# A change to a kernel

A Trainium2 kernel in Tile for eight cores. Each change is traced through the code before it is run; then its result is given, and at the end why.

## The inputs

From the reference program:

~~~python
kernel_name = 'mk_adj_ffn_d1_adj_r2_7227b1'
~~~

The reference program's inputs, by name, type and shape, before any split over the cores:

~~~text
x: bfloat16 [1354, 256]
adj: bfloat16 [1354, 1354]
L0_gnn_Wq: bfloat16 [256, 256]
L0_gnn_bq: bfloat16 [256]
L0_gnn_Wk: bfloat16 [256, 256]
L0_gnn_bk: bfloat16 [256]
L0_gnn_Wv: bfloat16 [256, 256]
L0_gnn_bv: bfloat16 [256]
L0_ffn_router_w: bfloat16 [256, 8]
L0_ffn_router_b: bfloat16 [8]
L0_ffn_w1: bfloat16 [8, 256, 512]
L0_ffn_b1: bfloat16 [8, 512]
L0_ffn_wg: bfloat16 [8, 512, 512]
L0_ffn_bg: bfloat16 [8, 512]
L0_ffn_wv: bfloat16 [8, 512, 512]
L0_ffn_bv: bfloat16 [8, 512]
L0_ffn_w2: bfloat16 [8, 512, 256]
L0_ffn_b2: bfloat16 [8, 256]
~~~

## The kernel

This version passes the check below. Lines that stand in the diff are not repeated here, as marked.

~~~python
# ... lines 1 to 10 stand in the diff
N = 1354
# ... lines 12 to 26 stand in the diff
        s["L0_ffn_" + k] = (ALL8, None, None)
    for k in ("b1", "bg", "bv"):
        s["L0_ffn_" + k] = (ALL8, None)
    return s
# ... lines 31 to 42 stand in the diff
    xk = sb.tile([128, 11, D], BF, name="xk")
    xo = sb.tile([QP, 2, D], BF, name="xo")
    wq = sb.tile([128, 2, D], BF, name="wq")
    wk = sb.tile([128, 2, D], BF, name="wk")
# ... lines 47 to 210 stand in the diff
            S[qi][c] = s
            nc.tensor.matmul(s[:, :cw], lhsT=id2b[:QP, :QP], rhs=adj[:, qi, c0:c0 + cw], start=True, stop=False)
            for k in range(2):
                nc.tensor.matmul(s[:, :cw], lhsT=tT[:, k, qi * QP:(qi + 1) * QP], rhs=xT[:, k, c0:c0 + cw], start=False, stop=(k == 1))
            nc.vector.reduce_max(out=mx[:, qi, c:c + 1], in_=s[:, :cw], axis=AX.X)
# ... lines 216 to 350 stand in the diff
~~~

## The check

Each version is built for the chip and then run in the instruction-level simulator with its race detector on. The run must end, and the outputs must be finite and agree with the reference within bounds. A version can fail by a data race, a semaphore race, a deadlock, NaN or inf, wrong values, a read of memory that it has not written, or a refusal by the build. The simulator fills memory that was never written with NaN and refuses most reads of bytes that still belong to an earlier tile. Tile gives a tile its slot at its first write; tiles of one tag take their slots in the order in which the code first writes them, while other ready work may be reordered; a deadlock over slots is found when the kernel is built. The race detector takes semaphore waits and drains, with what follows from them, as order. Queue order serves between TensorE's matmuls and transposes, except in the row-tile case below; on another engine it does not order a compute instruction's write after an earlier compute instruction's read, whatever the distance. It also counts as data races, when nothing orders them, two engines on one PSUM bank and 32-partition quadrant, reads included; two matmuls from different row tiles of one tiling mode into one bank and quadrant; and two Pool instructions in which different Q7 cores both read or both write the same 16 partitions, the cores being counted from each operand's start partition. A wait on an engine's compute instruction covers its earlier compute instructions. Most reads of SBUF or PSUM bytes last written under another tensor's name are refused, padding included.

## Change 1, to the kernel above

~~~diff
--- before.py
+++ after.py
@@ -1,10 +1,9 @@
 import concourse.bass as bass
-import concourse.tile as tile
 from concourse import mybir
-from concourse.masks import make_identity
 BF = mybir.dt.bfloat16
 F16 = mybir.dt.float16
 F32 = mybir.dt.float32
+U32 = mybir.dt.uint32
 ALU = mybir.AluOpType
 ACT = mybir.ActivationFunctionType
 AX = mybir.AxisListType
@@ -12,15 +11,14 @@
 D = 256
 H = 512
 E = 8
-STEP = 169
-QP = 86
-QO = (0, 85)
+QP = 85
 NQ = 2 * QP
 KT = [(i * 128, min(128, N - i * 128)) for i in range(11)]
 CH = [(0, 512), (512, 512), (1024, 330)]
 KG = ((0, 4), (4, 8), (8, 11))
 ALL8 = ("core_a", "core_b", "hbm")
 FP = 1024 + 16
+LAG = 4
 def input_shard_spec():
     s = {}
     for k in ("w1", "wg", "wv"):
@@ -31,12 +29,13 @@
 def kernel(tc, ins, outs):
     nc = tc.nc
     groups = [list(range(8))]
-    with tc.sbuf_pool(name="sb", bufs=1) as sb, tc.psum_pool(name="ps", bufs=6) as pp, tc.psum_pool(name="py", bufs=1) as py:
+    with tc.sbuf_pool(name="sb", bufs=1) as sb, tc.psum_pool(name="ps", bufs=8) as pp:
         fall = [sb.tile([128, 8, FP], BF, name=f"fall{h}") for h in range(2)]
         finr = sb.tile([QP, 8, 2 * D], BF, name="finr")
         with tc.collective(replica_groups=groups, shared_outs=[fall[0][:], fall[1][:], finr[:]], sems=3) as cc:
-            body(nc, tc, cc, sb, pp, py, fall, finr, ins, outs)
-def body(nc, tc, cc, sb, pp, py, fall, finr, ins, outs):
+            with tc.manual_schedule():
+                body(nc, tc, cc, sb, pp, fall, finr, ins, outs)
+def body(nc, tc, cc, sb, pp, fall, finr, ins, outs):
     def psum(shape, dt, name):
         return pp.tile(shape, dt, name=name, tag="ps")
     x = ins["x"]
@@ -47,164 +46,239 @@
     wv_a = sb.tile([128, 2, D], BF, name="wva")
     adj = sb.tile([QP, 2, N], BF, name="adj")
     w1 = sb.tile([128, 2, H], BF, name="w1")
-    wg = sb.tile([128, 4, H], BF, name="wg")
-    wv = sb.tile([128, 4, H], BF, name="wv")
+    wg = [sb.tile([128, 4, D], BF, name=f"wg{h}") for h in range(2)]
+    wv = [sb.tile([128, 4, D], BF, name=f"wv{h}") for h in range(2)]
     w2 = sb.tile([128, 2, E, 2, D], BF, name="w2")
     rw = sb.tile([128, 2, E], BF, name="rw")
     rb = sb.tile([1, E], BF, name="rb")
     b2 = sb.tile([E, D], BF, name="b2")
     bvr = sb.tile([1, D], BF, name="bvr")
     brow = sb.tile([14, 128], BF, name="brow")
-    start = nc.gpsimd.snap(nc.gpsimd.partition_id() * STEP)
-    for qi in range(2):
-        nc.gpsimd.dma_start(out=xo[:, qi, :], in_=x[bass.ds(start + QO[qi], QP), :])
+    id32 = sb.tile([128, 128], F32, name="id32")
+    id16 = sb.tile([128, 128], F16, name="id16")
+    idb = sb.tile([128, 128], BF, name="idb")
+    id2b = sb.tile([128, 128], BF, name="id2b")
+    ones_b = sb.tile([1, 128], BF, name="ones_b")
+    ones_f = sb.tile([1, 128], F32, name="ones_f")
+    eps = sb.tile([128, 1], F32, name="eps")
+    mvo = sb.tile([QP, 2, 2], F32, name="mvo")
+    rso = sb.tile([QP, 2], F32, name="rso")
+    xqh = sb.tile([QP, 2, D], F16, name="xqh")
+    xqT = sb.tile([128, 2, NQ], F16, name="xqT")
+    m16 = sb.tile([128, 2, D], F16, name="m16")
+    bT = sb.tile([128, 14], BF, name="bT")
+    bqk = sb.tile([128, 2], F32, name="bqk")
+    tT = sb.tile([128, 2, NQ], F16, name="tT")
+    mvk = sb.tile([128, 11, 2], F32, name="mvk")
+    rsk = sb.tile([128, 11], F32, name="rsk")
+    nbk = sb.tile([128, 11], F32, name="nbk")
+    xh = sb.tile([128, 11, D], F16, name="xh")
+    xT = sb.tile([128, 2, N], F16, name="xT")
+    w1T = sb.tile([128, 4, D], BF, name="w1T")
+    fsend = [sb.tile([128, FP], BF, name=f"fsend{h}") for h in range(2)]
+    wvT = sb.tile([128, 2, D], F16, name="wvT")
+    xbv = sb.tile([QP, 2, D], F32, name="xbv")
+    rwf = sb.tile([128, 2, E], F32, name="rwf")
+    rbf = sb.tile([1, E], F32, name="rbf")
+    mx = sb.tile([QP, 2, 3], F32, name="mx")
+    nmx = sb.tile([QP, 2], F32, name="nmx")
+    zc = sb.tile([QP, 2, 3], F32, name="zc")
+    rz = sb.tile([QP, 2], F32, name="rz")
+    P = [sb.tile([QP, N], F16, name=f"P{qi}") for qi in range(2)]
+    PT = [sb.tile([128, 11, QP], F16, name=f"PT{qi}") for qi in range(2)]
+    OT = [sb.tile([128, 2, QP], F16, name=f"OT{qi}") for qi in range(2)]
+    x1 = sb.tile([QP, 2, D], F32, name="x1")
+    x2 = sb.tile([QP, 2, D], F32, name="x2")
+    x2Tb = sb.tile([128, 2, NQ], BF, name="x2Tb")
+    x2Tf = sb.tile([128, 2, NQ], F32, name="x2Tf")
+    mv2 = sb.tile([QP, 2, 2], F32, name="mv2")
+    rs2 = sb.tile([QP, 2], F32, name="rs2")
+    g16 = sb.tile([QP, 2, E], F16, name="g16")
+    gT = sb.tile([E, NQ], F16, name="gT")
+    gbc = sb.tile([128, E, NQ], BF, name="gbc")
+    a0 = sb.tile([128, 32, NQ], BF, name="a0")
+    a1 = sb.tile([128, 32, NQ], BF, name="a1")
     for (i0, i1) in ((0, 4), (4, 8), (8, 10)):
         nc.sync.dma_start(out=xk[:, i0:i1, :], in_=x[i0 * 128:i1 * 128, :].rearrange("(n p) d -> p n d", p=128))
     nc.sync.dma_start(out=xk[:74, 10, :], in_=x[1280:N, :])
     nc.scalar.dma_start(out=wq[:], in_=ins["L0_gnn_Wq"].rearrange("(k p) d -> p k d", p=128))
     nc.scalar.dma_start(out=wk[:], in_=ins["L0_gnn_Wk"].rearrange("(k p) d -> p k d", p=128))
+    nc.scalar.preload_act_table_set("natural_log_exp_and_others")
+    pid = nc.gpsimd.partition_id()
+    start = nc.gpsimd.snap(nc.s_assert_within(pid * NQ - ((pid + 1) // 8) * (8 * NQ - N), 0, N - NQ))
+    nc.gpsimd.dma_start(out=xo[:], in_=x[bass.ds(start, NQ), :].rearrange("(q p) d -> p q d", q=2))
     nc.sync.dma_start(out=w1[:], in_=ins["L0_ffn_w1"][0].rearrange("(k p) f -> p k f", p=128))
-    nc.sync.dma_start(out=wg[:], in_=ins["L0_ffn_wg"][0].rearrange("(k p) f -> p k f", p=128))
-    nc.sync.dma_start(out=wv[:], in_=ins["L0_ffn_wv"][0].rearrange("(k p) f -> p k f", p=128))
-    nc.gpsimd.dma_start(out=brow[0:2, :], in_=ins["L0_gnn_bq"].rearrange("(k p) -> k p", p=128))
+    wsrc = {k: ins["L0_ffn_" + k][0].rearrange("(k p) (h f) -> h p k f", p=128, h=2) for k in ("wg", "wv")}
+    nc.sync.dma_start(out=brow[0:2, :], in_=ins["L0_gnn_bq"].rearrange("(k p) -> k p", p=128))
+    nc.sync.dma_start(out=wg[0][:], in_=wsrc["wg"][0])
+    nc.sync.dma_start(out=wv[0][:], in_=wsrc["wv"][0])
     for j, k in enumerate(("b1", "bg", "bv")):
-        nc.gpsimd.dma_start(out=brow[2 + 4 * j:6 + 4 * j, :], in_=ins["L0_ffn_" + k].rearrange("a (k p) -> (a k) p", p=128))
-    for qi in range(2):
-        nc.gpsimd.dma_start(out=adj[:, qi, :], in_=ins["adj"][bass.ds(start + QO[qi], QP), :])
+        nc.sync.dma_start(out=brow[2 + 4 * j:6 + 4 * j, :], in_=ins["L0_ffn_" + k].rearrange("a (k p) -> (a k) p", p=128))
+    nc.sync.dma_start(out=wg[1][:], in_=wsrc["wg"][1])
+    nc.sync.dma_start(out=wv[1][:], in_=wsrc["wv"][1])
+    nc.gpsimd.memset(id32[:], 0.0)
+    nc.gpsimd.affine_select(out=id32[:], in_=id32[:], compare_op=ALU.not_equal, fill=1.0, base=0, pattern=[[-1, 128]], channel_multiplier=1)
+    nc.gpsimd.tensor_copy(id16[:], id32[:])
+    nc.gpsimd.dma_start(out=adj[:], in_=ins["adj"][bass.ds(start, NQ), :].rearrange("(q p) d -> p q d", q=2))
+    nc.vector.memset(ones_b[:], 1.0)
+    nc.vector.memset(ones_f[:], 1.0)
+    nc.vector.memset(eps[:], 1e-5)
+    nc.vector.memset(mvk[:, 10, :], 1.0)
     nc.sync.dma_start(out=wv_a[:], in_=ins["L0_gnn_Wv"].rearrange("(k p) d -> p k d", p=128))
     nc.sync.dma_start(out=bvr[:], in_=ins["L0_gnn_bv"][:].unsqueeze(0))
     nc.sync.dma_start(out=rw[:], in_=ins["L0_ffn_router_w"].rearrange("(k p) e -> p k e", p=128))
     nc.sync.dma_start(out=rb[:], in_=ins["L0_ffn_router_b"][:].unsqueeze(0))
     nc.sync.dma_start(out=b2[:], in_=ins["L0_ffn_b2"][:, :])
     w2v = ins["L0_ffn_w2"].rearrange("e (h k p) d -> h p e k d", p=128, k=2)
-    for h in range(2):
-        for ft in range(2):
-            nc.sync.dma_start(out=w2[:, h, :, ft, :], in_=w2v[h][:, :, ft, :])
-    id32 = sb.tile([128, 128], F32, name="id32")
-    make_identity(nc, id32[:])
-    id16 = sb.tile([128, 128], F16, name="id16")
-    idb = sb.tile([128, 128], BF, name="idb")
-    id2b = sb.tile([128, 128], BF, name="id2b")
-    nc.gpsimd.tensor_copy(id16[:], id32[:])
-    nc.gpsimd.tensor_copy(idb[:], id32[:])
-    nc.gpsimd.tensor_scalar(out=id2b[:], in0=id32[:], scalar1=2.0, scalar2=0.0, op0=ALU.mult, op1=ALU.add)
-    ones_b = sb.tile([1, 128], BF, name="ones_b")
-    nc.vector.memset(ones_b[:], 1.0)
-    ones_f = sb.tile([1, 128], F32, name="ones_f")
-    nc.vector.memset(ones_f[:], 1.0)
-    eps = sb.tile([128, 1], F32, name="eps")
-    nc.vector.memset(eps[:], 1e-5)
-    nc.scalar.preload_act_table_set("natural_log_exp_and_others")
+    for ft in range(2):
+        nc.sync.dma_start(out=w2[:, 0, :, ft, :], in_=w2v[0][:, :, ft, :])
     def rstd(out, var):
         p = out.shape[0]
         nc.scalar.activation(out, var, ACT.Ln, bias=eps[:p, :])
         nc.scalar.activation(out, out, ACT.Exp, scale=-0.5)
-    mvo = sb.tile([QP, 2, 2], F32, name="mvo")
-    rso = sb.tile([QP, 2], F32, name="rso")
-    xqh = sb.tile([QP, 2, D], F16, name="xqh")
-    xqT = sb.tile([128, 2, NQ], F16, name="xqT")
-    ps_q = psum([128, 2, NQ], F16, "ps_q")
-    for qi in range(2):
-        st = sb.tile([128, 6], F32, name="st_o", tag="st", bufs=6)
-        nc.vector.bn_stats(out=st[:QP, :], in_=xo[:, qi, :])
-        nc.vector.bn_aggr(out=mvo[:, qi, :], in_=st[:QP, :])
-    rstd(rso[:], mvo[:, :, 1])
-    for qi in range(2):
-        nc.vector.tensor_scalar(out=xqh[:, qi, :], in0=xo[:, qi, :], scalar1=mvo[:, qi, 0:1], scalar2=rso[:, qi:qi + 1], op0=ALU.subtract, op1=ALU.mult)
+    def bn(out, src):
+        p = src.shape[0]
+        st = sb.tile([128, 6], F32, name="st", tag="st", bufs=8)
+        nc.vector.bn_stats(out=st[:p, :], in_=src)
+        nc.vector.bn_aggr(out=out, in_=st[:p, :])
+    def key_stats(i):
+        p = KT[i][1]
+        bn(mvk[:p, i, :], xk[:p, i, :])
+    def key_stats_act(i):
+        p = KT[i][1]
+        scr = sb.tile([128, D], BF, name="scr", tag="scr", bufs=2)
+        nc.scalar.activation(scr[:p, :], xk[:p, i, :], ACT.Copy, scale=1.0 / D, accum_out=mvk[:p, i, 0:1])
+        nc.scalar.activation(scr[:p, :], xk[:p, i, :], ACT.Square, scale=1.0 / 16.0, accum_out=mvk[:p, i, 1:2])
+    def key_fix(i):
+        p = KT[i][1]
+        nc.vector.scalar_tensor_tensor(out=nbk[:p, i:i + 1], in0=mvk[:p, i, 0:1], scalar=-1.0, in1=mvk[:p, i, 0:1], op0=ALU.mult, op1=ALU.mult)
+        nc.vector.tensor_tensor(out=mvk[:p, i, 1:2], in0=mvk[:p, i, 1:2], in1=nbk[:p, i:i + 1], op=ALU.add)
+    def key_nb(g):
+        i0, i1 = KG[g]
+        nc.vector.scalar_tensor_tensor(out=nbk[:, i0:i1], in0=mvk[:, i0:i1, 0], scalar=-1.0, in1=rsk[:, i0:i1], op0=ALU.mult, op1=ALU.mult)
+    def key_norm(i, eng):
+        p = KT[i][1]
+        eng.tensor_scalar(out=xh[:p, i, :], in0=xk[:p, i, :], scalar1=rsk[:p, i:i + 1], scalar2=nbk[:p, i:i + 1], op0=ALU.mult, op1=ALU.add)
+    def key_rstd(g):
+        i0, i1 = KG[g]
+        rstd(rsk[:, i0:i1], mvk[:, i0:i1, 1])
+    ps_x = [None] * 3
+    def key_tr(i):
+        g = i // 4
+        k0, p = KT[i]
+        if ps_x[g] is None:
+            ps_x[g] = psum([128, 2, 512], F16, f"ps_x{g}")
         for k in range(2):
-            nc.tensor.transpose(ps_q[:, k, qi * QP:(qi + 1) * QP], xqh[:, qi, k * 128:(k + 1) * 128], id16[:QP, :QP])
+            nc.tensor.transpose(ps_x[g][:, k, k0 - g * 512:k0 - g * 512 + p], xh[:p, i, k * 128:(k + 1) * 128], id16[:p, :p])
+    def key_evac(g):
+        c0, cw = CH[g]
+        nc.scalar.copy(xT[:, :, c0:c0 + cw], ps_x[g][:, :, :cw])
     ps_m = psum([128, 2, D], F32, "ps_m")
     for dh in range(2):
         for ok in range(2):
             nc.tensor.matmul(ps_m[:, dh, :], lhsT=wq[:, ok, dh * 128:(dh + 1) * 128], rhs=wk[:, ok, :], start=(ok == 0), stop=(ok == 1))
-    m16 = sb.tile([128, 2, D], F16, name="m16")
+    for i in (0, 1, 2):
+        key_stats(i)
+    key_stats_act(3)
+    key_fix(3)
+    key_rstd(0)
+    for i in (4, 5):
+        key_stats(i)
+    key_nb(0)
+    key_norm(0, nc.vector)
+    key_norm(1, nc.gpsimd)
+    key_stats(6)
+    key_stats_act(7)
+    key_norm(2, nc.vector)
+    key_norm(3, nc.gpsimd)
+    nc.gpsimd.tensor_copy(idb[:], id32[:])
     nc.scalar.activation(m16[:], ps_m[:], ACT.Copy, scale=1.0 / 16.0)
+    for qi in range(2):
+        bn(mvo[:, qi, :], xo[:, qi, :])
+    key_fix(7)
+    rstd(rso[:], mvo[:, :, 1])
+    key_rstd(1)
+    for i in (8, 9):
+        key_stats(i)
+    for i in range(4):
+        key_tr(i)
+    for qi in range(2):
+        nc.vector.tensor_scalar(out=xqh[:, qi, :], in0=xo[:, qi, :], scalar1=mvo[:, qi, 0:1], scalar2=rso[:, qi:qi + 1], op0=ALU.subtract, op1=ALU.mult)
+    key_nb(1)
+    key_norm(4, nc.vector)
+    key_norm(5, nc.gpsimd)
+    key_stats(10)
+    key_norm(6, nc.vector)
+    key_norm(7, nc.gpsimd)
+    key_evac(0)
+    key_rstd(2)
+    ps_q = psum([128, 2, 2, QP + 1], F16, "ps_q")
+    for qi in range(2):
+        for k in range(2):
+            nc.tensor.transpose(ps_q[:, k, qi, :QP], xqh[:, qi, k * 128:(k + 1) * 128], id16[:QP, :QP])
+    nc.vector.tensor_copy(xqT[:].rearrange("p k (q t) -> p k q t", q=2), ps_q[:, :, :, :QP])
     ps_b = psum([128, 14], BF, "ps_b")
     nc.tensor.transpose(ps_b[:], brow[:], idb[:14, :14])
-    bT = sb.tile([128, 14], BF, name="bT")
     nc.scalar.copy(bT[:], ps_b[:])
+    ps_t = psum([128, 2, NQ], F32, "ps_t")
+    for dh in range(2):
+        for dk in range(2):
+            nc.tensor.matmul(ps_t[:, dh, :], lhsT=m16[:, dk, dh * 128:(dh + 1) * 128], rhs=xqT[:, dk, :], start=(dk == 0), stop=(dk == 1))
     ps_bq = psum([128, 2], F32, "ps_bq")
     for dh in range(2):
         for ok in range(2):
             nc.tensor.matmul(ps_bq[:, dh:dh + 1], lhsT=wk[:, ok, dh * 128:(dh + 1) * 128], rhs=bT[:, ok:ok + 1], start=(ok == 0), stop=(ok == 1))
-    bqk = sb.tile([128, 2], F32, name="bqk")
     nc.scalar.activation(bqk[:], ps_bq[:], ACT.Copy, scale=1.0 / 16.0)
-    nc.vector.tensor_copy(xqT[:], ps_q[:])
-    ps_t = psum([128, 2, NQ], F32, "ps_t")
-    for dh in range(2):
-        for dk in range(2):
-            nc.tensor.matmul(ps_t[:, dh, :], lhsT=m16[:, dk, dh * 128:(dh + 1) * 128], rhs=xqT[:, dk, :], start=(dk == 0), stop=(dk == 1))
-    tT = sb.tile([128, 2, NQ], F16, name="tT")
     for dh in range(2):
         nc.scalar.activation(tT[:, dh, :], ps_t[:, dh, :], ACT.Identity, bias=bqk[:, dh:dh + 1])
-    mvk = sb.tile([128, 11, 2], F32, name="mvk")
-    rsk = sb.tile([128, 11], F32, name="rsk")
-    nbk = sb.tile([128, 11], F32, name="nbk")
-    nc.vector.memset(mvk[:, 10, :], 1.0)
-    xh = sb.tile([128, 11, D], F16, name="xh")
-    xT = sb.tile([128, 2, N], F16, name="xT")
-    scr = sb.tile([128, D], BF, name="scr", tag="scr", bufs=2)
-    for gi, (i0, i1) in enumerate(KG):
-        for i in range(i0, i1):
-            k0, p = KT[i]
-            if i % 4 == 3:
-                nc.scalar.activation(scr[:p, :], xk[:p, i, :], ACT.Copy, scale=1.0 / D, accum_out=mvk[:p, i, 0:1])
-                nc.scalar.activation(scr[:p, :], xk[:p, i, :], ACT.Square, scale=1.0 / 16.0, accum_out=mvk[:p, i, 1:2])
-                nc.vector.scalar_tensor_tensor(out=nbk[:p, i:i + 1], in0=mvk[:p, i, 0:1], scalar=-1.0, in1=mvk[:p, i, 0:1], op0=ALU.mult, op1=ALU.mult)
-                nc.vector.tensor_tensor(out=mvk[:p, i, 1:2], in0=mvk[:p, i, 1:2], in1=nbk[:p, i:i + 1], op=ALU.add)
-            else:
-                st = sb.tile([128, 6], F32, name="st_k", tag="st", bufs=6)
-                nc.vector.bn_stats(out=st[:p, :], in_=xk[:p, i, :])
-                nc.vector.bn_aggr(out=mvk[:p, i, :], in_=st[:p, :])
-        rstd(rsk[:, i0:i1], mvk[:, i0:i1, 1])
-        nc.vector.scalar_tensor_tensor(out=nbk[:, i0:i1], in0=mvk[:, i0:i1, 0], scalar=-1.0, in1=rsk[:, i0:i1], op0=ALU.mult, op1=ALU.mult)
-        ps_x = psum([128, 2, 512], F16, "ps_x")
-        for i in range(i0, i1):
-            k0, p = KT[i]
-            if i % 2 == 0:
-                nc.vector.tensor_scalar(out=xh[:p, i, :], in0=xk[:p, i, :], scalar1=rsk[:p, i:i + 1], scalar2=nbk[:p, i:i + 1], op0=ALU.mult, op1=ALU.add)
-            else:
-                nc.gpsimd.tensor_scalar(out=xh[:p, i, :], in0=xk[:p, i, :], scalar1=rsk[:p, i:i + 1], scalar2=nbk[:p, i:i + 1], op0=ALU.mult, op1=ALU.add)
-            for k in range(2):
-                nc.tensor.transpose(ps_x[:, k, k0 - i0 * 128:k0 - i0 * 128 + p], xh[:p, i, k * 128:(k + 1) * 128], id16[:p, :p])
-        c0, cw = CH[gi]
-        nc.scalar.copy(xT[:, :, c0:c0 + cw], ps_x[:, :, :cw])
-    fsend = [sb.tile([128, FP], BF, name=f"fsend{h}") for h in range(2)]
     ps_w1 = psum([128, 4, D], BF, "ps_w1")
     for dk in range(2):
         for hk in range(4):
             nc.tensor.transpose(ps_w1[:, hk, dk * 128:(dk + 1) * 128], w1[:, dk, hk * 128:(hk + 1) * 128], idb[:])
-    w1T = sb.tile([128, 4, D], BF, name="w1T")
-    nc.scalar.copy(w1T[:], ps_w1[:])
-    ps_bf = psum([128, 8], F32, "ps_bf")
-    for h in range(2):
+    nc.vector.tensor_copy(w1T[:, 0:2, :], ps_w1[:, 0:2, :])
+    nc.scalar.copy(w1T[:, 2:4, :], ps_w1[:, 2:4, :])
+    for i in range(4, 8):
+        key_tr(i)
+    key_nb(2)
+    key_norm(8, nc.vector)
+    key_norm(9, nc.gpsimd)
+    key_norm(10, nc.vector)
+    key_evac(1)
+    nc.gpsimd.tensor_scalar(out=id2b[:], in0=id32[:], scalar1=2.0, scalar2=0.0, op0=ALU.mult, op1=ALU.add)
+    ps_bf = psum([128, 2, 4], F32, "ps_bf")
+    def fuse_bias(h):
         for j, w in enumerate((wg, wv)):
             for f2 in range(2):
-                ft = 2 * h + f2
-                col = 4 * h + 2 * j + f2
+                col = 2 * j + f2
                 for hk in range(4):
-                    nc.tensor.matmul(ps_bf[:, col:col + 1], lhsT=w[:, hk, ft * 128:(ft + 1) * 128], rhs=bT[:, 2 + hk:3 + hk], start=(hk == 0), stop=(hk == 3))
-    for h in range(2):
+                    nc.tensor.matmul(ps_bf[:, h, col:col + 1], lhsT=w[h][:, hk, f2 * 128:(f2 + 1) * 128], rhs=bT[:, 2 + hk:3 + hk], start=(hk == 0), stop=(hk == 3))
         bo = fsend[h][:, 1024:].bitcast(F32)
         for j in range(2):
-            nc.vector.tensor_tensor(out=bo[:, 2 * j:2 * j + 2], in0=ps_bf[:, 4 * h + 2 * j:4 * h + 2 * j + 2], in1=bT[:, 6 + 4 * j + 2 * h:8 + 4 * j + 2 * h], op=ALU.add)
-        nc.vector.memset(bo[:, 4:8], 0.0)
-    def fuse(h):
-        for dk in range(2):
-            ps_f = psum([128, 2, D], F32, "ps_f")
-            for j, w in enumerate((wg, wv)):
-                for hk in range(4):
-                    nc.tensor.matmul(ps_f[:, j, :], lhsT=w1T[:, hk, dk * 128:(dk + 1) * 128], rhs=w[:, hk, h * D:(h + 1) * D], start=(hk == 0), stop=(hk == 3))
-            nc.scalar.copy(fsend[h][:, dk * 512:(dk + 1) * 512], ps_f[:].rearrange("p j f -> p (j f)"))
-        inc = cc.remote_dma_broadcast_einops(fall[h][:].bitcast(mybir.dt.uint32), fsend[h][:].bitcast(mybir.dt.uint32), remote_sem=cc.sems[h], repeat="R p f -> S p R f")
+            nc.vector.tensor_tensor(out=bo[:, 2 * j:2 * j + 2], in0=ps_bf[:, h, 2 * j:2 * j + 2], in1=bT[:, 6 + 4 * j + 2 * h:8 + 4 * j + 2 * h], op=ALU.add)
+    def fuse(h, dk, eng):
+        ps_f = psum([128, 2, D], F32, "ps_f")
+        for j, w in enumerate((wg, wv)):
+            for hk in range(4):
+                nc.tensor.matmul(ps_f[:, j, :], lhsT=w1T[:, hk, dk * 128:(dk + 1) * 128], rhs=w[h][:, hk, :], start=(hk == 0), stop=(hk == 3))
+        dst = fsend[h][:, dk * 512:(dk + 1) * 512]
+        srcp = ps_f[:].rearrange("p j f -> p (j f)")
+        if eng is nc.scalar:
+            nc.scalar.copy(dst, srcp)
+        else:
+            eng.tensor_copy(dst, srcp)
+    def send(h):
+        inc = cc.remote_dma_broadcast_einops(fall[h][:].bitcast(U32), fsend[h][:].bitcast(U32), remote_sem=cc.sems[h], repeat="R p f -> S p R f")
         cc.wait_inc(cc.sems[h], inc, acquire=[fall[h][:]])
-    fuse(0)
+    for h in range(2):
+        nc.gpsimd.memset(fsend[h][:, 1024 + 8:], 0.0)
+    fuse(0, 0, nc.scalar)
+    for i in range(8, 11):
+        key_tr(i)
+    key_evac(2)
+    fuse(0, 1, nc.vector)
+    fuse_bias(0)
+    send(0)
     S = [[None] * 3, [None] * 3]
-    mx = sb.tile([QP, 2, 3], F32, name="mx")
-    nmx = sb.tile([QP, 2], F32, name="nmx")
-    zc = sb.tile([QP, 2, 3], F32, name="zc")
-    rz = sb.tile([QP, 2], F32, name="rz")
-    P = [sb.tile([QP, N], F16, name=f"P{qi}") for qi in range(2)]
     def scores(qi):
         for c, (c0, cw) in enumerate(CH):
             s = psum([QP, 512], F32, f"S{qi}{c}")
@@ -216,135 +290,170 @@
         nc.vector.tensor_reduce(out=nmx[:, qi:qi + 1], in_=mx[:, qi, :], axis=AX.X, op=ALU.max, negate=True)
         for c, (c0, cw) in enumerate(CH):
             nc.scalar.activation(P[qi][:, c0:c0 + cw], S[qi][c][:, :cw], ACT.Exp, bias=nmx[:, qi:qi + 1], accum_out=zc[:, qi, c:c + 1])
+    def p_tr(qi, g, eng):
+        i0, i1 = KG[g]
+        ps_p = psum([128, 4, QP + 1], F16, f"ps_p{qi}")
+        for i in range(i0, i1):
+            k0, kp = KT[i]
+            nc.tensor.transpose(ps_p[:kp, i - i0, :QP], P[qi][:, k0:k0 + kp], id16[:QP, :QP])
+        if g < 2:
+            eng.tensor_copy(PT[qi][:, i0:i1, :], ps_p[:, :i1 - i0, :QP])
+        else:
+            eng.tensor_copy(PT[qi][:, 8:10, :], ps_p[:, 0:2, :QP])
+            eng.tensor_copy(PT[qi][:74, 10, :], ps_p[:74, 2, :QP])
+    def pv(qi):
+        ps_o = psum([128, 2, QP], F32, f"ps_o{qi}")
+        for dh in range(2):
+            for i in range(11):
+                k0, kp = KT[i]
+                nc.tensor.matmul(ps_o[:, dh, :], lhsT=xh[:kp, i, dh * 128:(dh + 1) * 128], rhs=PT[qi][:kp, i, :], start=(i == 0), stop=(i == 10))
+        nc.vector.tensor_copy(OT[qi][:], ps_o[:])
+    def zsum(qi):
         nc.vector.reduce_sum(out=rz[:, qi:qi + 1], in_=zc[:, qi, :], axis=AX.X)
         nc.vector.reciprocal(rz[:, qi:qi + 1], rz[:, qi:qi + 1])
+    def project(qi):
+        ps_a = psum([QP, D], F32, f"ps_a{qi}")
+        for dh in range(2):
+            nc.tensor.matmul(ps_a[:], lhsT=OT[qi][:, dh, :], rhs=wvT[:, dh, :], start=(dh == 0), stop=(dh == 1))
+        nc.vector.scalar_tensor_tensor(out=x1[:, qi, :], in0=ps_a[:], scalar=rz[:, qi:qi + 1], in1=xbv[:, qi, :], op0=ALU.mult, op1=ALU.add)
+        bn(mv2[:, qi, :], x1[:, qi, :])
+        rstd(rs2[:, qi:qi + 1], mv2[:, qi, 1:2])
+    def norm2(qi):
+        nc.vector.tensor_scalar(out=x2[:, qi, :], in0=x1[:, qi, :], scalar1=mv2[:, qi, 0:1], scalar2=rs2[:, qi:qi + 1], op0=ALU.subtract, op1=ALU.mult)
+    def turn2(qi):
+        q0 = qi * QP
+        ps_2 = psum([128, 2, QP], F32, f"ps_2{qi}")
+        for k in range(2):
+            nc.tensor.transpose(ps_2[:, k, :], x2[:, qi, k * 128:(k + 1) * 128], id32[:QP, :QP])
+        nc.scalar.copy(x2Tf[:, :, q0:q0 + QP], ps_2[:])
+        nc.vector.tensor_copy(x2Tb[:, :, q0:q0 + QP], ps_2[:])
+    yacc = [None, None]
+    def residual(qi):
+        for dt in range(2):
+            nc.tensor.matmul(yacc[dt][:, qi * QP:(qi + 1) * QP], lhsT=x1[:, qi, dt * 128:(dt + 1) * 128], rhs=id32[:QP, :QP], start=(qi == 0), stop=False)
+    m8 = [sb.tile([QP, 8], F32, name=f"m8{qi}") for qi in range(2)]
+    ng = [sb.tile([QP, 1], F32, name=f"ng{qi}") for qi in range(2)]
+    zz = [sb.tile([QP, 1], F32, name=f"zz{qi}") for qi in range(2)]
+    ee = [sb.tile([QP, E], F32, name=f"ee{qi}") for qi in range(2)]
+    gg = [sb.tile([QP, E], F32, name=f"gg{qi}") for qi in range(2)]
+    ps_r = [None, None]
+    def route_a(qi):
+        q0 = qi * QP
+        ps_r[qi] = psum([QP, E], F32, f"ps_r{qi}")
+        nc.tensor.matmul(ps_r[qi][:], lhsT=ones_f[:, :QP], rhs=rbf[:], start=True, stop=False)
+        for k in range(2):
+            nc.tensor.matmul(ps_r[qi][:], lhsT=x2Tf[:, k, q0:q0 + QP], rhs=rwf[:, k, :], start=False, stop=(k == 1))
+        nc.vector.max(out=m8[qi][:], in_=ps_r[qi][:])
+        nc.vector.tensor_scalar(out=ng[qi][:], in0=m8[qi][:, 0:1], scalar1=-1.0, scalar2=None, op0=ALU.mult)
+        nc.scalar.activation(ee[qi][:], ps_r[qi][:], ACT.Exp, bias=ng[qi][:], accum_out=zz[qi][:])
+    def route_b(qi):
+        nc.vector.reciprocal(zz[qi][:], zz[qi][:])
+        nc.vector.scalar_tensor_tensor(out=gg[qi][:], in0=ps_r[qi][:], scalar=m8[qi][:, 1:2], in1=ee[qi][:], op0=ALU.is_ge, op1=ALU.mult)
+        nc.vector.tensor_scalar(out=g16[:, qi, :], in0=gg[qi][:], scalar1=zz[qi][:], scalar2=None, op0=ALU.mult)
     scores(0)
+    nc.gpsimd.tensor_copy(rwf[:], rw[:])
+    nc.gpsimd.tensor_copy(rbf[:], rb[:])
     scores(1)
+    ps_bv = psum([128, D], F32, "ps_bv")
+    nc.tensor.matmul(ps_bv[:QP, :], lhsT=ones_b[:, :QP], rhs=bvr[:], start=True, stop=True)
+    p_tr(0, 0, nc.vector)
+    p_tr(0, 1, nc.vector)
+    p_tr(0, 2, nc.vector)
+    fuse(1, 0, nc.scalar)
+    pv(0)
+    zsum(0)
     ps_wv = psum([128, 2, D], BF, "ps_wv")
     for ok in range(2):
         for dh in range(2):
             nc.tensor.transpose(ps_wv[:, dh, ok * 128:(ok + 1) * 128], wv_a[:, ok, dh * 128:(dh + 1) * 128], idb[:])
-    wvT = sb.tile([128, 2, D], F16, name="wvT")
     nc.scalar.copy(wvT[:], ps_wv[:])
-    ps_bv = psum([128, D], F32, "ps_bv")
-    nc.tensor.matmul(ps_bv[:QP, :], lhsT=ones_b[:, :QP], rhs=bvr[:], start=True, stop=True)
-    xbv = sb.tile([QP, 2, D], F32, name="xbv")
     for qi in range(2):
         nc.vector.tensor_tensor(out=xbv[:, qi, :], in0=ps_bv[:QP, :], in1=xo[:, qi, :], op=ALU.add)
-    rwf = sb.tile([128, 2, E], F32, name="rwf")
-    nc.gpsimd.tensor_copy(rwf[:], rw[:])
-    rbf = sb.tile([1, E], F32, name="rbf")
-    nc.gpsimd.tensor_copy(rbf[:], rb[:])
-    x1 = sb.tile([QP, 2, D], F32, name="x1")
-    x2 = sb.tile([QP, 2, D], F32, name="x2")
-    x2Tb = sb.tile([128, 2, NQ], BF, name="x2Tb")
-    x2Tf = sb.tile([128, 2, NQ], F32, name="x2Tf")
-    mv2 = sb.tile([QP, 2, 2], F32, name="mv2")
-    rs2 = sb.tile([QP, 2], F32, name="rs2")
-    g16 = sb.tile([QP, 2, E], F16, name="g16")
-    gT = sb.tile([E, NQ], F16, name="gT")
-    gbc = sb.tile([128, E, NQ], BF, name="gbc")
-    def attend(qi):
-        q0 = qi * QP
-        PT = sb.tile([128, 11, QP], F16, name=f"PT{qi}")
-        for (i0, i1) in KG:
-            ps_p = psum([128, 4, QP], F16, f"ps_p{qi}")
-            for i in range(i0, i1):
-                k0, kp = KT[i]
-                nc.tensor.transpose(ps_p[:kp, i - i0, :], P[qi][:, k0:k0 + kp], id16[:QP, :QP])
-            if i1 < 11:
-                nc.vector.tensor_copy(PT[:, i0:i1, :], ps_p[:, :i1 - i0, :])
-            else:
-                nc.vector.tensor_copy(PT[:, 8:10, :], ps_p[:, 0:2, :])
-                nc.vector.tensor_copy(PT[:74, 10, :], ps_p[:74, 2, :])
-        ps_o = psum([128, 2, QP], F32, f"ps_o{qi}")
-        for dh in range(2):
-            for i in range(11):
-                k0, kp = KT[i]
-                nc.tensor.matmul(ps_o[:, dh, :], lhsT=xh[:kp, i, dh * 128:(dh + 1) * 128], rhs=PT[:kp, i, :], start=(i == 0), stop=(i == 10))
-        OT = sb.tile([128, 2, QP], F16, name=f"OT{qi}")
-        nc.vector.tensor_copy(OT[:], ps_o[:])
-        ps_a = psum([QP, D], F32, f"ps_a{qi}")
-        for dh in range(2):
-            nc.tensor.matmul(ps_a[:], lhsT=OT[:, dh, :], rhs=wvT[:, dh, :], start=(dh == 0), stop=(dh == 1))
-        nc.vector.scalar_tensor_tensor(out=x1[:, qi, :], in0=ps_a[:], scalar=rz[:, qi:qi + 1], in1=xbv[:, qi, :], op0=ALU.mult, op1=ALU.add)
-        st = sb.tile([128, 6], F32, name="st2", tag="st", bufs=6)
-        nc.vector.bn_stats(out=st[:QP, :], in_=x1[:, qi, :])
-        nc.vector.bn_aggr(out=mv2[:, qi, :], in_=st[:QP, :])
-        rstd(rs2[:, qi:qi + 1], mv2[:, qi, 1:2])
-        nc.vector.tensor_scalar(out=x2[:, qi, :], in0=x1[:, qi, :], scalar1=mv2[:, qi, 0:1], scalar2=rs2[:, qi:qi + 1], op0=ALU.subtract, op1=ALU.mult)
-        ps_2 = psum([128, 2, QP], F32, f"ps_2{qi}")
-        for k in range(2):
-            nc.tensor.transpose(ps_2[:, k, :], x2[:, qi, k * 128:(k + 1) * 128], id32[:QP, :QP])
-        nc.vector.tensor_copy(x2Tb[:, :, q0:q0 + QP], ps_2[:])
-        nc.scalar.copy(x2Tf[:, :, q0:q0 + QP], ps_2[:])
-    def route(qi):
-        q0 = qi * QP
-        ps_r = psum([QP, E], F32, f"ps_r{qi}")
-        nc.tensor.matmul(ps_r[:], lhsT=ones_f[:, :QP], rhs=rbf[:], start=True, stop=False)
-        for k in range(2):
-            nc.tensor.matmul(ps_r[:], lhsT=x2Tf[:, k, q0:q0 + QP], rhs=rwf[:, k, :], start=False, stop=(k == 1))
-        m8 = sb.tile([QP, 8], F32, name=f"m8{qi}")
-        ng = sb.tile([QP, 1], F32, name=f"ng{qi}")
-        zz = sb.tile([QP, 1], F32, name=f"zz{qi}")
-        ee = sb.tile([QP, E], F32, name=f"ee{qi}")
-        gg = sb.tile([QP, E], F32, name=f"gg{qi}")
-        nc.vector.max(out=m8[:], in_=ps_r[:])
-        nc.vector.tensor_scalar(out=ng[:], in0=m8[:, 0:1], scalar1=-1.0, scalar2=None, op0=ALU.mult)
-        nc.scalar.activation(ee[:], ps_r[:], ACT.Exp, bias=ng[:], accum_out=zz[:])
-        nc.vector.reciprocal(zz[:], zz[:])
-        nc.vector.scalar_tensor_tensor(out=gg[:], in0=ps_r[:], scalar=m8[:, 1:2], in1=ee[:], op0=ALU.is_ge, op1=ALU.mult)
-        nc.vector.tensor_scalar(out=g16[:, qi, :], in0=gg[:], scalar1=zz[:], scalar2=None, op0=ALU.mult)
-    attend(0)
-    fuse(1)
-    attend(1)
-    route(0)
-    route(1)
-    for e2 in range(4):
+    p_tr(1, 0, nc.vector)
+    p_tr(1, 1, nc.vector)
+    p_tr(1, 2, nc.vector)
+    project(0)
+    fuse(1, 1, nc.scalar)
+    fuse_bias(1)
+    norm2(0)
+    pv(1)
+    zsum(1)
+    send(1)
+    for ft in range(2):
+        nc.gpsimd.dma_start(out=w2[:, 1, :, ft, :], in_=w2v[1][:, :, ft, :])
+    yacc[0] = psum([128, NQ], F32, "yacc0")
+    yacc[1] = psum([128, NQ], F32, "yacc1")
+    turn2(0)
+    project(1)
+    residual(0)
+    route_a(0)
+    norm2(1)
+    route_b(0)
+    residual(1)
+    turn2(1)
+    route_a(1)
+    route_b(1)
+    nc.scalar.preload_act_table(ACT.Silu)
+    def gates(e2, eng):
         ps_gb = psum([128, 2, NQ], F32, "ps_gb")
         for j in range(2):
             for qi in range(2):
                 nc.tensor.matmul(ps_gb[:, j, qi * QP:(qi + 1) * QP], lhsT=g16[:, qi, 2 * e2 + j:2 * e2 + j + 1].to_broadcast([QP, 128]), rhs=id16[:QP, :QP], start=True, stop=True)
-        nc.scalar.copy(gbc[:, 2 * e2:2 * e2 + 2, :], ps_gb[:])
-    ps_g = psum([E, NQ], F16, "ps_g")
-    for qi in range(2):
-        nc.tensor.transpose(ps_g[:, qi * QP:(qi + 1) * QP], g16[:, qi, :], id16[:QP, :QP])
-    nc.scalar.copy(gT[:], ps_g[:])
-    yacc = [py.tile([128, NQ], F32, name=f"yacc{dt}") for dt in range(2)]
-    a0 = sb.tile([128, 32, NQ], BF, name="a0")
-    a1 = sb.tile([128, 32, NQ], BF, name="a1")
-    for h in range(2):
-        for e in range(8):
-            bias = fall[h][:, e, 1024:].bitcast(F32)
-            for f2 in range(2):
-                s = 16 * h + 2 * e + f2
-                gv = psum([128, 2, NQ], F32, "gv")
-                for j in range(2):
-                    for k in range(2):
-                        c0 = k * 512 + j * 256 + f2 * 128
-                        nc.tensor.matmul(gv[:, j, :], lhsT=fall[h][:, e, c0:c0 + 128], rhs=x2Tb[:, k, :], start=(k == 0), stop=(k == 1))
-                sg = sb.tile([128, NQ], BF, name="sg", tag="sg", bufs=4)
-                nc.scalar.activation(sg[:], gv[:, 0, :], ACT.Silu, bias=bias[:, f2:f2 + 1])
-                nc.vector.scalar_tensor_tensor(out=a0[:, s, :], in0=gv[:, 1, :], scalar=bias[:, 2 + f2:3 + f2], in1=sg[:], op0=ALU.add, op1=ALU.mult)
-                eng = nc.gpsimd if f2 else nc.vector
-                eng.tensor_tensor(out=a1[:, s, :], in0=a0[:, s, :], in1=gbc[:, e, :], op=ALU.mult)
-                for dt in range(2):
-                    nc.tensor.matmul(yacc[dt][:], lhsT=w2[:, h, e, f2, dt * 128:(dt + 1) * 128], rhs=a1[:, s, :], start=(s == 0), stop=False)
-    for dt in range(2):
-        nc.tensor.matmul(yacc[dt][:], lhsT=b2[:, dt * 128:(dt + 1) * 128], rhs=gT[:], start=False, stop=True)
-    yT = sb.tile([128, 2, NQ], F32, name="yT")
+        if eng is nc.scalar:
+            nc.scalar.copy(gbc[:, 2 * e2:2 * e2 + 2, :], ps_gb[:])
+        else:
+            eng.tensor_copy(gbc[:, 2 * e2:2 * e2 + 2, :], ps_gb[:])
+    def gated_bias():
+        ps_g = psum([E, 2, QP + 1], F16, "ps_g")
+        for qi in range(2):
+            nc.tensor.transpose(ps_g[:, qi, :QP], g16[:, qi, :], id16[:QP, :QP])
+        nc.vector.tensor_copy(gT[:].rearrange("p (q t) -> p q t", q=2), ps_g[:, :, :QP])
+        for dt in range(2):
+            nc.tensor.matmul(yacc[dt][:], lhsT=b2[:, dt * 128:(dt + 1) * 128], rhs=gT[:], start=False, stop=False)
+    GATES = {0: (0, nc.vector), 2: (1, nc.scalar), 5: (2, nc.vector), 8: (3, nc.scalar)}
+    def second(s):
+        h, e, f2 = s // 16, (s % 16) // 2, s % 2
+        for dt in range(2):
+            nc.tensor.matmul(yacc[dt][:], lhsT=w2[:, h, e, f2, dt * 128:(dt + 1) * 128], rhs=a1[:, s, :], start=False, stop=(s == 31))
+    for s in range(32):
+        h, e, f2 = s // 16, (s % 16) // 2, s % 2
+        bias = fall[h][:, e, 1024:].bitcast(F32)
+        gv = psum([128, 2, NQ], F32, "gv")
+        for j in range(2):
+            for k in range(2):
+                c0 = k * 512 + j * 256 + f2 * 128
+                nc.tensor.matmul(gv[:, j, :], lhsT=fall[h][:, e, c0:c0 + 128], rhs=x2Tb[:, k, :], start=(k == 0), stop=(k == 1))
+        if s in GATES:
+            gates(*GATES[s])
+        if s == 3:
+            gated_bias()
+        sg = sb.tile([128, NQ], BF, name="sg", tag="sg", bufs=4)
+        nc.scalar.activation(sg[:], gv[:, 0, :], ACT.Silu, bias=bias[:, f2:f2 + 1])
+        nc.vector.scalar_tensor_tensor(out=a0[:, s, :], in0=gv[:, 1, :], scalar=bias[:, 2 + f2:3 + f2], in1=sg[:], op0=ALU.add, op1=ALU.mult)
+        eng = nc.vector if s % 3 == 0 or s >= 30 else nc.gpsimd
+        eng.tensor_tensor(out=a1[:, s, :], in0=a0[:, s, :], in1=gbc[:, e, :], op=ALU.mult)
+        if s >= LAG:
+            second(s - LAG)
+    for s in range(32 - LAG, 32):
+        second(s)
+    yT = sb.tile([128, 2, NQ], BF, name="yT")
     nc.vector.tensor_copy(yT[:, 0, :], yacc[0][:])
     nc.scalar.copy(yT[:, 1, :], yacc[1][:])
     fin = sb.tile([QP, 2, D], BF, name="fin")
     for qi in range(2):
-        ps_y = psum([QP, 2, 128], F32, f"ps_y{qi}")
+        ps_y = psum([QP, D], BF, f"ps_y{qi}")
         for dt in range(2):
-            nc.tensor.transpose(ps_y[:, dt, :], yT[:, dt, qi * QP:(qi + 1) * QP], id32[:])
-        nc.vector.tensor_tensor(out=fin[:, qi, :], in0=ps_y[:].rearrange("p a b -> p (a b)"), in1=x1[:, qi, :], op=ALU.add)
+            nc.tensor.transpose(ps_y[:, dt * 128:(dt + 1) * 128], yT[:, dt, qi * QP:(qi + 1) * QP], idb[:])
+        if qi == 0:
+            nc.vector.tensor_copy(fin[:, qi, :], ps_y[:])
+        else:
+            nc.scalar.copy(fin[:, qi, :], ps_y[:])
     inc = cc.remote_dma_broadcast_einops(finr[:], fin[:].rearrange("p a b -> p (a b)"), remote_sem=cc.sems[2], repeat="R p f -> S p R f")
     cc.wait_inc(cc.sems[2], inc, acquire=[finr[:]])
+    lap = 8 * NQ - N
     fv = finr[:].rearrange("p r (q d) -> p r q d", q=2)
-    ov = outs[0][0:STEP * 8, :].rearrange("(r t) d -> t r d", r=8)
-    nc.sync.dma_start(out=ov[0:QP], in_=fv[:, :, 0, :])
-    nc.scalar.dma_start(out=ov[QP:STEP], in_=fv[1:1 + STEP - QP, :, 1, :])
-    nc.sync.dma_start(out=outs[0][STEP * 8:N, :], in_=fv[QP - 2:QP, 7, 1, :])
+    ov = outs[0][0:NQ * 7, :].rearrange("(r q p) d -> q p r d", r=7, q=2)
+    nc.sync.dma_start(out=ov[0], in_=fv[:, 0:7, 0, :])
+    nc.scalar.dma_start(out=ov[1], in_=fv[:, 0:7, 1, :])
+    nc.sync.dma_start(out=outs[0][NQ * 7:N - QP, :], in_=fv[lap:, 7, 0, :])
+    nc.scalar.dma_start(out=outs[0][N - QP:N, :], in_=fv[:, 7, 1, :])
~~~

### Trace

1. The hunks in order.
   - Header: drops the `make_identity` import, adds `U32`, sets `QP = 85` (NQ = 170), adds `LAG = 4`.
   - Pools: one PSUM pool of 8 slots, tag "ps", where there were 6 plus 2 for `yacc`. `body` runs under `tc.manual_schedule()`.
   - Tiles: `wg`/`wv` are split by half and SBUF tiles are hoisted.
   - Loads: new `start`, `xo`/`adj` by one DMA each, identity by `affine_select`.
   - Keys: helpers `key_stats`, `key_fix`, `key_nb`, `key_norm`, `key_tr`, `key_evac`, interleaved by hand.
   - PSUM: padded `ps_q`, `ps_p`, `ps_g`; `ps_bf` kept across both halves.
   - Attention and routing: split into pieces; `residual` adds x1 into `yacc` on TensorE.
   - FFN: one loop over 32 slots, second matmul lagging by 4; `yT` in bf16; new output indices.

2. Rows. `start` is pid*170 minus 6 only when (pid+1)//8 is 1, with 8*170-1354 = 6. Core 0: 0. Core 3: 510. Core 7: 1190-6 = 1184 = N-NQ, the upper limit of the assert. `"(q p) d -> p q d"` puts row start+85q+p into `xo[p, q]`, and `adj` has the same layout. Output: rows 0 to 1189 come from r = 0..6. For core 7, `fv[lap:, 7, 0, :]` holds 85-6 = 79 rows beginning at 1190, and the target 1190:1269 has 79. The last 85 rows fill 1269:1354. Every row is written once.

3. Does the odd 85 spoil a 2-byte transpose? The Trainium skill's PSUM page says such transposes write pairs in 4-byte words and an odd count zeroes the next half-word. `ps_q` steps 86*2 = 172 bytes, a multiple of 4, so the zero falls in column 85, which `:QP` leaves out. `ps_p` (`[128, 4, 86]`) and `ps_g` (`[E, 2, 86]`) have the same pitch. The key transposes are 128 or 74 wide, `ps_y` 128 wide, `ps_b` 14: all even, on 4-byte starts. `ps_2` is fp32. The padding catches every odd case.

4. Key groups. `mvk[:, 10, :]` is set to 1 before `key_stats(10)` writes 74 partitions, so `key_rstd(2)` reads no unwritten bytes.
   - Group 0: stats 0 to 2, act 3, fix 3, then rstd and nb.
   - Group 1: stats 4, 5, 6, act 7, fix 7 all stand before `key_rstd(1)`.
   - Group 2: stats 8, 9, 10 stand before `key_rstd(2)`, and `key_nb(2)` before norms 8 to 10.
   
   `key_fix(3)` uses `nbk` column 3 as scratch and `key_nb(0)` rewrites it later. For i = 10, `key_tr` writes 256:330 of `ps_x2`, and `key_evac(2)` copies 330 columns. Producers precede readers in the text.

5. Identities. `affine_select` keeps 0 where p-j is not 0 and fills 1 on the diagonal. `id16` precedes the first `key_tr`, `idb` precedes `ps_b`, `id2b` precedes `scores(0)`. The Pool ops start at partition 0, so each core stays on its own 16 partitions.

6. Do slots run out with written order fixed? Tiles draw on a free pool of 8.
   - `ps_bf` lives from `fuse_bias(0)` to `fuse_bias(1)`.
   - `scores(0)` adds three tiles whose Exp readers stand inside the same function; `scores(1)` adds three more. With all six still unread that makes 7, and `ps_bv` makes 8. Every S reader is already issued before `ps_p` asks for a slot.
   - Around `pv(0)`: `ps_bf`, `ps_bv`, a `ps_p`, `ps_f`, `ps_o0`, `ps_wv`: six.
   - FFN: two `yacc` plus short-lived `gv`, `ps_gb`, `ps_g`. The lag holds `a1`, not PSUM, and `a1` has a place per s.
   
   No tile needs a slot whose release depends on later code.

7. `yacc` bits. `residual(0)` writes columns 0:85 with `start=True`. By the PSUM page that clears the bits of the whole bank on all four quadrants, M being 128. `residual(1)` writes 85:170 with `start=False`: bits clear there, so it overwrites. `gated_bias` at s = 3 and `second(0)` at s = 4 find both column ranges set and add. `second(31)` carries stop. The two `yacc` tiles are in separate banks, so neither start disturbs the other. The value is x1.T plus the experts plus the bias, matching the removed final add of x1. All operands start at partition 0, so no second row tile of one mode shows up.

8. `ps_bf` has the same concern. Each column's four matmuls finish before the next start in the bank, and `fuse_bias(1)` starts only after columns of h = 0 are complete. Clearing bits leaves their data alone.

9. Gate order. Experts 0,1 are written at s = 0, 2,3 at s = 2 (needed at 4), 4,5 at s = 5 (needed at 8), 6,7 at s = 8 (needed at 12). The second half reuses them. `gT` precedes its matmuls. `second(s-4)` at s = 4 reads `a1` place 0, written four trips before; the tail runs 28 to 31.

10. Bank sharing: `ps_w1` is copied by VectorE (0:2) and ScalarE (2:4), both in one 2 KiB bank. Is that a collision? They are accesses to one tile, and Tile serialises same-bank pairs of two engines within a tensor. Nothing printed shows that the manual schedule drops semaphores; it fixes order. `ps_2` has the same pair.

11. Sends. `fsend[h]` columns 0:1024 come from `fuse(h, 0)` and `fuse(h, 1)`, 1024:1032 from `bo`, 1032:1040 from the Pool memset, all before `send(h)`. So no byte goes out unwritten. Could the waits, now at fixed places, hang? Each core starts its broadcast before it waits on `cc.sems[h]`, and the data of `send(0)` needs nothing from another core. The same holds for `send(1)`; on sems[2] too each core starts its broadcast before it waits. `w2[:, 1]` is loaded after `send(1)` and used at s = 16.

12. Operands. bf16 `yT` with `idb` gives a bf16 `ps_y`; `fin` is bf16 as before, so only one rounding moves. Pool touches no PSUM: `p_tr` and `gates` get vector or scalar, and `eng` in the loop reads SBUF only. SBUF is far below the limit: the large ones are 33 KB `fall`, 16 KB `w2`, 22 KB `a0`/`a1`. No Exp or Ln follows the Silu preload.

13. Weighing. The riskiest new access is `residual(1)` accumulating without start into columns 85:170, closed by `start=(qi == 0)` in `residual(0)` clearing the full bank. Next come the shared-bank copies of `ps_w1`, closed by Tile's per-tensor bank order. What remains is unseen behaviour of the manual schedule. The forecast is that the version passes.

Verdict before the run: it passes the check (chance of passing: 79 in 100).

### Result

The version passed the check.

## Why change 1 passed

A near version read memory that it had not written, or went out of bounds:

~~~text
concourse.bass_interp.WorkerFailure: Worker process crashed during simulation: 1 (exit code 1), 2 (exit code 1), 3 (exit code 1), 4 (exit code 1), 5 (exit code 1), 6 (exit code 1), 7 (exit code 1), 8 (exit code 1)
Worker 1 raised RuntimeError: Attempt to read data for sbuf tensor gbc_170 (id: 71) accessed memory that's uninitialized
(The other workers' errors are in this exception's `raised`, and on stderr.)
~~~

From that version to this one:

~~~diff
--- before.py
+++ after.py
@@ -411,5 +411,5 @@
         for dt in range(2):
             nc.tensor.matmul(yacc[dt][:], lhsT=b2[:, dt * 128:(dt + 1) * 128], rhs=gT[:], start=False, stop=False)
-    GATES = {1: (0, nc.vector), 2: (1, nc.scalar), 5: (2, nc.vector), 8: (3, nc.scalar)}
+    GATES = {0: (0, nc.vector), 2: (1, nc.scalar), 5: (2, nc.vector), 8: (3, nc.scalar)}
     def second(s):
         h, e, f2 = s // 16, (s % 16) // 2, s % 2
~~~

One place that was easy to break was the hand-written order in the FFN loop. At trip s the `a1` product reads `gbc[:, e, :]` with e = (s % 16) // 2, and the only writer of `gbc` is `gates`, called only in the trips that `GATES` names, ahead of that trip's read. Trips 0 and 1 use expert 0, so `GATES` must hold a key no later than 0. `GATES = {0: (0, nc.vector), 2: (1, nc.scalar), 5: (2, nc.vector), 8: (3, nc.scalar)}` does so: pairs of experts are written at s = 0, 2, 5, 8 and first read at s = 0, 4, 8, 12. In the last case but one, 4,5 are written at 5 and read at 8.

The near version had key 1 in place of 0. There trip 0 reads `gbc[:, 0, :]` on VectorE one trip before `gates(0, nc.vector)` is traced. A read traced before its writer has no write to depend on, so it meets bytes that its tile has not written. The message names `gbc_170` as uninitialized, which is this tile. It gives no index, but the code leaves one place: with key 1, trip 0's read of expert 0 is the only `gbc` read that stands ahead of its writer.

The rule comes from the code's order and the message: in an unrolled loop like this one, a read traced ahead of its only writer gets bytes that its tile has not written.

The trace in hindsight. The forecast was right. Step 9 decided it: "Experts 0,1 are written at s = 0", with each later pair before its first use; recounted, 2,3 at 2 for 4, 4,5 at 5 for 8, and 6,7 at 8 for 12 hold. Step 13 nevertheless named `residual(1)` as the riskiest access, while the near run shows the gate table to be a fragile place.

No conclusion of the trace is proved false, but a premise of step 11 is. It speaks of waits "now at fixed places", yet `cc.wait_inc` as called here runs nothing and holds no engine: it declares the count, and this core's later accesses of the `acquire=` buffers wait for it. The finding that nothing hangs stands. Step 11 also puts the use of `w2[:, 1]` at s = 16; that is the argument of `second(16)`, which the lag calls at trip 20, still after the load. Step 10 rested on a guess, that `tc.manual_schedule()` keeps the semaphores; the pass settles it for this kernel in the simulator. The pass also bears out the results of steps 6 and 11 there: no deadlock over slots and no hang in the collectives. Behaviour on a chip was not run.

To carry over. When a change places producers in a loop by a hand-written table of trips, find for each entry the first trip that reads its slice and check that the write is traced earlier, the first trip included.
